# A change to a kernel

A Trainium2 kernel in raw Bass. Each change is traced through the code before it is run; then its result is given, and at the end why.

## The inputs

From the reference program:

~~~python
kernel_name = 'mk_cond_seq_d4_seqx_r4_331e31'
~~~

The reference program's inputs, by name, type and shape:

~~~text
x: float32 [16, 256, 256]
cond_1024: float32 [16, 256]
mask_BxS_bk0: bool [16, 256]
L0_cond_W_mod: float32 [256, 1536]
L0_cond_b_mod: float32 [1536]
L0_cond_W_qkv: float32 [256, 3072]
L0_cond_W_out: float32 [1024, 256]
L0_cond_b_out: float32 [256]
L0_cond_W1: float32 [256, 1024]
L0_cond_b1: float32 [1024]
L0_cond_W2: float32 [1024, 256]
L0_cond_b2: float32 [256]
L1_cond_norm1_w: float32 [256]
L1_cond_film1_w: float32 [256, 512]
L1_cond_film1_b: float32 [512]
L1_cond_q_w: float32 [256, 256]
L1_cond_q_b: float32 [256]
L1_cond_k_w: float32 [256, 256]
L1_cond_k_b: float32 [256]
L1_cond_v_w: float32 [256, 256]
L1_cond_v_b: float32 [256]
L1_cond_proj_w: float32 [256, 256]
L1_cond_proj_b: float32 [256]
L1_cond_norm2_w: float32 [256]
L1_cond_film2_w: float32 [256, 512]
L1_cond_film2_b: float32 [512]
L1_cond_mlp_w1: float32 [256, 1024]
L1_cond_mlp_b1: float32 [1024]
L1_cond_mlp_w2: float32 [1024, 256]
L1_cond_mlp_b2: float32 [256]
L2_cond_qkv_w: float32 [256, 768]
L2_cond_proj_w: float32 [256, 256]
L2_cond_proj_b: float32 [256]
L2_cond_fc1_w: float32 [256, 1024]
L2_cond_fc1_b: float32 [1024]
L2_cond_fc2_w: float32 [1024, 256]
L2_cond_fc2_b: float32 [256]
L2_cond_ada1_w: float32 [256, 256]
L2_cond_ada1_b: float32 [256]
L2_cond_ada2_w: float32 [256, 1536]
L2_cond_ada2_b: float32 [1536]
L3_cond_W_ada: float32 [256, 256]
L3_cond_b_ada: float32 [256]
L3_cond_ln1_g: float32 [256]
L3_cond_ln1_b: float32 [256]
L3_cond_Wqkv: float32 [3072, 256]
L3_cond_qn_g: float32 [64]
L3_cond_qn_b: float32 [64]
L3_cond_kn_g: float32 [64]
L3_cond_kn_b: float32 [64]
L3_cond_Wout: float32 [256, 1024]
L3_cond_mlp_g: float32 [256]
L3_cond_mlp_b: float32 [256]
L3_cond_Wgate: float32 [8, 256]
L3_cond_fc1s: float32 [8, 1024, 256]
L3_cond_b1s: float32 [8, 1024]
L3_cond_fc2s: float32 [8, 256, 1024]
L3_cond_b2s: float32 [8, 256]
~~~

## The kernel

This version passes the check below. Parts that the changes do not touch are left out, as marked.

~~~python
import math
from contextlib import ExitStack, contextmanager
import numpy as np
import concourse.bass as bass
from concourse import mybir
F32 = mybir.dt.float32
F32R = mybir.dt.float32r
U8 = mybir.dt.uint8
U32 = mybir.dt.uint32
I32 = mybir.dt.int32
ALU = mybir.AluOpType
ACT = mybir.ActivationFunctionType
AX = mybir.AxisListType
P = 128
B, N, D = 16, 256, 256
TT = N // P
KD = D // P
TILES = B * TT
MLP = 1024
MC = MLP // P
E = 8
CAP = B * N // E
SC = CAP // P
# ... lines 24 to 30 left out
COL_AT = {}
# ... lines 32 to 36 left out
NROW = 3584
# ... lines 38 to 40 left out
NGATE = 8
@contextmanager
def semaphores(nc, g, prefix):
    ctx, made = ExitStack(), []
    def sem(name):
        made.append(ctx.enter_context(nc.semaphore(f"{prefix}_{name}")))
        return made[-1]
# ... lines 48 to 55 left out
        sb = lambda n, s, d=F32: ctx.enter_context(nc.sbuf_tensor(f"c_{n}", s, d))
# ... lines 57 to 62 left out
        rows_b, raw = sb("rows", [B, NROW]), sb("raw", [B, 1536])
        gates = sb("gates", [B, NGATE, D])
# ... lines 65 to 67 left out
        rest_in, stored, made, silu_done, h_done, h1_done = (sem(n) for n in ("rest_in", "stored", "made", "silu", "h", "h1_done"))
        ada_done, row_done, film_done, col_done = sem("ada_done"), sem("row_done"), sem("film_done"), sem("col_done")
        cleared, raw_done, gate_done, gain_done, moved_done, mod_done = (
            sem(n) for n in ("cleared", "raw_done", "gate_done", "gain_done", "moved_done", "mod_done"))
# ... lines 72 to 180 left out
            V.tensor_copy(scales("L3a"), wide("L3_cond_ln1_g")).then_inc(mod_done, 1)
            dve.wait_ge(moved_done, 1)
            V.tensor_tensor(shifts("L3a"), moved[:], wide("L3_cond_ln1_b"), ALU.add).then_inc(mod_done, 1)
# ... lines 184 to 189 left out
def split_weights(nc, engines, stage, sems, pieces, centre=None):
    sp, act, dve = engines
    landed, hi_done, lo_done = sems
    flat = lambda ap: ap if len(ap.shape) == 2 else ap.rearrange("p c n -> p (c n)")
    like = lambda ap, hi: ap if len(hi.shape) == 2 else ap.rearrange("p (c n) -> p c n", n=hi.shape[2])
    def sync_share():
        for n, (src, hi, lo, c) in enumerate(pieces):
            if n >= 2:
                sp.wait_ge(lo_done, n - 1)
            w = flat(hi).shape[-1]
            sp.dma_start(like(stage[:, n % 2, 0:w], hi), src).then_inc(landed[n % 2], 16)
    def scalar_share():
        for n, (src, hi, lo, c) in enumerate(pieces):
            w = flat(hi).shape[-1]
            if c:
                act.wait_ge(centre[1], 2 * sum(x[3] for x in pieces[:n]) + 2)
            act.wait_ge(landed[n % 2], 16 * (n // 2 + 1))
            nc.scalar.activation(flat(hi), stage[:, n % 2, 0:w], ACT.Copy).then_inc(hi_done, 1)
    def vector_share():
        seen = 0
        for n, (src, hi, lo, c) in enumerate(pieces):
            w = flat(hi).shape[-1]
            if c:
                means, steps = centre
                dve.wait_ge(landed[n % 2], 16 * (n // 2 + 1))
                heads = stage[:, n % 2, 0:w].rearrange("p (h d) -> p h d", d=64)
                if seen:
                    dve.wait_ge(steps, 2 * seen)
                nc.vector.tensor_reduce(means[:], heads, AX.X, ALU.add).then_inc(steps, 1)
                dve.wait_ge(steps, 2 * seen + 1)
                mb = means[:].unsqueeze(2).to_broadcast([P, w // 64, 64])
                nc.vector.scalar_tensor_tensor(heads, mb, -1.0 / 64, heads, ALU.mult, ALU.add).then_inc(steps, 1)
                seen += 1
            dve.wait_ge(hi_done, n + 1)
            if lo is None:
                dve.sem_inc(lo_done, 1)
                continue
            nc.vector.tensor_tensor(flat(lo), stage[:, n % 2, 0:w], flat(hi).bitcast(F32), ALU.subtract).then_inc(lo_done, 1)
# ... lines 228 to 230 left out
        self.nc, self.dve, self.nm, self.n, self.s, self.bufs, self.g, self.eps = nc, dve, nm, n, s, bufs, g, eps
    def take(self, i, outs, gate, ready):
        nc, dve, s, (y, y2, stats, mv, ve, rstd, y_bias) = self.nc, self.dve, self.s, self.bufs
# ... lines 234 to 250 left out
        nc, dve, s, n, (y, y2, stats, mv, ve, rstd, y_bias) = self.nc, self.dve, self.s, self.n, self.bufs
# ... lines 252 to 262 left out
        nc, dve, s, n, (y, y2, stats, mv, ve, rstd, y_bias) = self.nc, self.dve, self.s, self.n, self.bufs
# ... lines 264 to 278 left out
def head256(nc, t, g, nm):
    with semaphores(nc, g, nm) as sem, ExitStack() as ctx:
        sb = lambda n, s, d=F32: ctx.enter_context(nc.sbuf_tensor(f"{nm}_{n}", s, d))
# ... lines 282 to 286 left out
        raw = sb("raw", [P, 4, KD * D])
        w_hi, w_lo = sb("w_hi", [P, 4, KD * D], F32R), sb("w_lo", [P, 4, KD * D], F32R)
        pair = lambda n: [w[:, n, :].rearrange("p (k n) -> p k n", n=D) for w in (w_hi, w_lo)]
        wq, wk, wv, wo = (pair(n) for n in range(4))
# ... lines 291 to 298 left out
        mx, nmx, total, share = sb("mx", [P, TT]), sb("nmx", [P, TT]), sb("total", [P, TT]), sb("share", [P, TT])
        prob, prob_t = sb("prob", [P, TT, N]), sb("prob_t", [P, TT, N])
        o = [sb(f"o{j}", [P, KD, N], F32R) for j in range(2)]
        scale = D ** -0.5
# ... lines 303 to 305 left out
        diag_done, spread_done, v_row_done = sem("diag"), sem("spread"), sem("v_row_done")
# ... lines 307 to 324 left out
            def gated_wait(s, val):
                pool.wait_ge(s, val)
                pool.sem_inc(passed, 1)
# ... lines 328 to 497 left out
        def _(dve):
            V = nc.vector
            tile = lambda n: g["x"][:, bass.ds(n, 1), :].squeeze(1)
            column = lambda row, j: g["mod"][:, row, bass.ds(j, 1)]
            def moments(j, first):
                if not first:
# ... lines 504 to 509 stand in the diff
                    V.bn_aggr(mv[:, tt, :], stats[:, tt, :]).then_inc(aggr_done, 1)
# ... lines 511 to 523 left out
            def x_low(j):
                dve.wait_ge(xhi_done, j + 1)
                V.tensor_tensor(xt[1][:], xm[:], xt[0][:].bitcast(F32), ALU.subtract).then_inc(xlo_done, 1)
# ... lines 527 to 558 left out
            def o_low(j):
                dve.wait_ge(ohi_done, j + 1)
                V.tensor_tensor(o[1][:].rearrange("p c n -> p (c n)"), o_ps[:], o[0][:].rearrange("p c n -> p (c n)").bitcast(F32),
                                ALU.subtract).then_inc(olo_done, 1)
            def body(i, first, more, more2, more3):
# ... lines 564 to 570 left out
                if more:
# ... lines 572 to 582 stand in the diff
            modulate(0, True)
            x_low(0)
            for n in range(4):
                dve.wait_ge(whi_done, n + 1)
# ... lines 587 to 596 stand in the diff
            dve.wait_ge(v_row_done, 1)
# ... lines 598 to 600 left out
            body(B - 3, False, True, True, False)
# ... lines 602 to 607 stand in the diff
    cols = g["cols"]
    col = lambda n: cols[:, COL_AT[n]:COL_AT[n] + 1]
    with semaphores(nc, g, nm) as sem, ExitStack() as ctx:
        sb = lambda n, s, d=F32: ctx.enter_context(nc.sbuf_tensor(f"{nm}_{n}", s, d))
# ... lines 612 to 615 left out
        turns = st_ps[0] + st_ps[1]
# ... lines 617 to 623 stand in the diff
        xt = [sb(f"xt{j}", [P, KD, N], F32R) for j in range(2)]
# ... lines 625 to 627 left out
        mx, shift = sb("mx", [P, 2, 2, TT]), sb("shift", [P, 4, 2, TT, 64], F32R)
# ... lines 629 to 634 left out
        if qknorm:
            raw = g["raw"]
            o_raw = raw[:, PAIRS:U, :]
            sq = prob[:, 0:2, :, :].rearrange("p s h n -> p (s h) n")
# ... lines 639 to 645 stand in the diff
            gate, y = sb("gate", [P, 2, D]), sb("y", [P, TT, D])
        landed, v_landed, o_landed = ([sem(f"{x}{n}") for n in range(size)] for x, size in (("landed", 8), ("vland", 2), ("oland", 2)))
        hi_done, lo_done, pre, made, spread_in, spread_done = (sem(x) for x in (
            "hi_done", "lo_done", "pre", "made", "spread_in", "spread_done"))
# ... lines 650 to 653 left out
        s_done, mx_done, shift_done, half_done, st_done, p_done = (sem(x) for x in ("s", "mx", "shift", "half", "st", "p"))
        pv_done, sums_done, o_done = sem("pv"), sem("sums"), sem("o")
        rsum_done, rsum_hi_done, both_done, halves_done = sem("rsum"), sem("rsum_hi"), sem("both"), sem("halves")
        over_done, on_done, ohi_done, olo_done = sem("over"), sem("on"), sem("ohi"), sem("olo")
# ... lines 658 to 669 stand in the diff
                    pieces.append((t[nm + name][k * P:(k + 1) * P, at], v[:, j, 512 * k:512 * k + 512] if half else prob[:, j, k, :],
# ... lines 671 to 674 left out
        spread32, spread_q32 = (o_raw[:, 2 * j:2 * j + 2, :].rearrange("p c n -> p (c n)") for j in range(2))
        SPREADS = 128 + 64 * qknorm
        @block.sync
        def _(sp):
            for n, (src, dst, _, _) in enumerate(pieces):
                sp.dma_start(dst, src).then_inc(landed[n], 16)
            for k in range(KD):
                sp.dma_start(v_stage[k], t[nm + "_wv"][k * P:(k + 1) * P, :]).then_inc(v_landed[k], 16)
# ... lines 683 to 687 left out
            heads = t["spread_" + nm][0:2 * U, :]
# ... lines 689 to 717 left out
        def _(pool):
            def gated_wait(s, val):
                pool.wait_ge(s, val)
                pool.sem_inc(passed, 1)
# ... lines 722 to 724 left out
            def tail(j):
                gated_wait(gate_in, 32 * j + 32)
                gated_wait(xn_done, j + 1)
                tiles, row = g["x"][:, bass.ds(j * TT, TT), :], gate[:, 1, :]
# ... lines 729 to 731 left out
            nc.gpsimd.tensor_tensor(neg64[:], g["neg_ident"][:, 0:64], g["neg_ident"][:, 64:128], ALU.add).then_inc(pre, 1)
# ... lines 733 to 786 left out
        def _(act):
# ... lines 788 to 888 left out
            if qknorm:
                nc.scalar.preload_act_table_set("natural_log_exp_and_others")
# ... lines 891 to 900 stand in the diff
                A(wv[0][:, k, :], v_stage[k], ACT.Copy).then_inc(wv_hi, 1)
            act.wait_ge(spread_in, SPREADS)
            ins = A(spread[:], spread32, ACT.Copy)
            if qknorm:
                ins = A(spread_q[:], spread_q32, ACT.Copy)
                act.wait_ge(consts, 1)
            ins.then_inc(spread_done, 1)
            act.wait_ge(spread_done, 1)
# ... lines 909 to 916 left out
        def _(pe):
# ... lines 918 to 939 left out
            def project(j, n):
# ... lines 941 to 943 left out
                for tt in range(TT):
                    for h in range(2):
                        c, at = 2 * n + h, h * N + tt * P
                        last = three(o_ps[:, tt * D:(tt + 1) * D], [o[:, n % 2, at:at + P] for o in (o_hi, o_lo)],
                                     [w[:, c, :] for w in wo], c == 0 and tt == 0, c == U - 1)
                last.then_inc(out_done, 1)
# ... lines 950 to 956 stand in the diff
                    for part, w in ((0, wq), (1, wk)):
# ... lines 958 to 1163 left out
                sums(2, True)
# ... lines 1165 to 1171 stand in the diff
            with pe.Fori(1, B - 1) as i:
# ... lines 1173 to 1181 left out
        def _(dve):
# ... lines 1183 to 1207 left out
            def x_low(j):
                dve.wait_ge(xhi_done, j + 1)
                V.tensor_tensor(xt[1][:], xm, xt[0][:].bitcast(F32), ALU.subtract).then_inc(xlo_done, 1)
# ... lines 1211 to 1223 left out
            def o_low(j, n):
                dve.wait_ge(ohi_done, PAIRS * j + n + 1)
                V.tensor_tensor(o_lo[:, n % 2, :], o32[:, n % 2, :], o_hi[:, n % 2, :].bitcast(F32), ALU.subtract).then_inc(olo_done, 1)
# ... lines 1227 to 1341 left out
            if qknorm:
                V.memset(eps_col[:], EPS).then_inc(consts, 1)
            V.tensor_reduce(low_row[:], g["ident"][:].rearrange("p (q r) -> p q r", r=32)[:, :, PAIRS:2 * PAIRS], AX.XY, ALU.add).then_inc(rows_made, 1)
# ... lines 1345 to 1349 left out
            x_low(0)
# ... lines 1351 to 1370 stand in the diff
            with dve.Fori(1, B - 1) as i:
# ... lines 1372 to 1375 left out
            for n in range(PAIRS):
                over(B - 1, n)
                o_low(B - 1, n)
# ... lines 1379 to 1387 stand in the diff
        st_ps = [[pb(f"st{j}{h}") for h in range(2)] for j in range(2)]
        s_ps = [pb("s0"), pb("s1")]
# ... lines 1390 to 1418 stand in the diff
        pv_done, o_done, sums_done = sem("pv"), sem("o"), sem("sums")
        rsum_done, rsum_hi_done, rsum_lo_done = sem("rsum"), sem("rsum_hi"), sem("rsum_lo")
        over_done, on_done, ohi_done, olo_done, out_done = (sem(x) for x in ("over", "on", "ohi", "olo", "out"))
# ... lines 1422 to 1453 stand in the diff
            clear_used(sp, g)
        @block.gpsimd
        def _(pool):
            G = nc.gpsimd
            def gated_wait(s, val):
                pool.wait_ge(s, val)
                pool.sem_inc(passed, 1)
            def tokens(i):
                G.tensor_copy(xn[:], g["x"][:, bass.ds(i * TT, TT), :]).then_inc(xn_done, 1)
# ... lines 1463 to 1488 stand in the diff
                tiles, gate = g["x"][:, bass.ds(j * TT, TT), :], lambda k: gates[:, k, bass.ds(j, 1), :].to_broadcast([P, TT, D])
                G.tensor_tensor(tiles, tiles, gate(1), ALU.add).then_inc(xh_done, 1)
                gated_wait(ve_done, j + 1)
                G.tensor_tensor(rstd[:], ve[:], g["mhalf"][:, 0:TT], ALU.pow).then_inc(rstd_done, 1)
# ... lines 1493 to 1497 left out
                G.tensor_tensor(y2[:], y2[:], gate(0), ALU.mult).then_inc(y_step, 1)
                gated_wait(y_step, 3 * j + 2)
                gated_wait(xh_done, j + 1)
                G.tensor_tensor(tiles, tiles, y2[:], ALU.add).then_inc(y_step, 1)
# ... lines 1502 to 1520 left out
        def _(act):
            A = nc.scalar.activation
# ... lines 1523 to 1534 left out
            def body(i, first, final):
                for u in range(U):
                    for w in (2 * u, 2 * u + 1):
                        for h in range(2):
                            act.wait_ge(st_done, 4 * U * i + 2 * w + h + 1)
                            A(prob[:, 2 * (w % 2) + h, :], st_ps[w % 2][h][:], ACT.Exp, scale=0.25).then_inc(p_done, 1)
                    if u == 0:
                        act.wait_ge(vps_done, i + 1)
                        A(v[:, :, :, 0:16], v_ps[:].rearrange("p (t h d) -> p t h d", t=TT, d=16), ACT.Copy).then_inc(v_done, 1)
# ... lines 1544 to 1553 left out
                    if u % 2:
# ... lines 1555 to 1569 stand in the diff
            with act.Fori(1, B - 1) as i:
# ... lines 1571 to 1576 left out
        def _(pe):
# ... lines 1578 to 1630 left out
            def body(i, first, final):
# ... lines 1632 to 1653 left out
                for u in range(U):
                    slot = U * i + u
                    ahead, beyond = not final or u < U - 1, not final or u < U - 2
# ... lines 1657 to 1706 left out
                    if u == 2:
# ... lines 1708 to 1715 stand in the diff
                qk(c, c)
# ... lines 1717 to 1720 left out
            pe.wait_ge(mx_done, 4)
# ... lines 1722 to 1731 stand in the diff
# ... lines 1732 to 1737 left out
        def _(dve):
            V = nc.vector
            def x_low(j):
                dve.wait_ge(xhi_done, j + 1)
                V.tensor_tensor(xt[1][:].rearrange("p k n -> p (k n)"), xt_ps[:], xt[0][:].rearrange("p k n -> p (k n)").bitcast(F32),
                                ALU.subtract).then_inc(xlo_done, 1)
# ... lines 1744 to 1752 left out
            def o_low(j, n):
                dve.wait_ge(ohi_done, PIECES * j + n + 1)
                V.tensor_tensor(o_lo[:, n, :], o32[:, n, :], o_hi[:, n, :].bitcast(F32), ALU.subtract).then_inc(olo_done, 1)
# ... lines 1756 to 1782 left out
            def body(i, first, final):
                for u in range(U):
                    slot = U * i + u
                    ahead = not final or u < U - 1
# ... lines 1787 to 1807 left out
                    if u == 0 and not final:
# ... lines 1809 to 1824 stand in the diff
# ... lines 1825 to 1834 left out
            for n in range(PIECES):
                o_low(B - 1, n)
            take(B - 1)
            moments(B - 1)
# ... lines 1839 to 1845 stand in the diff
        sb = lambda n, s, d=F32: ctx.enter_context(nc.sbuf_tensor(f"{nm}_{n}", s, d))
        pb = lambda n: ctx.enter_context(nc.psum_tensor(f"{nm}_{n}", [P, 512], F32))
# ... lines 1848 to 1851 left out
        stage = sb("stage", [P, 2, 1024])
        xn, xm = sb("xn", [P, T4, D]), sb("xm", [P, KD, NN])
        xt = [sb(f"xt{j}", [P, KD, NN], F32R) for j in range(2)]
        stats, mv = sb("stats", [P, T4, 6]), sb("mv", [P, T4, 2])
# ... lines 1856 to 1863 stand in the diff
# ... lines 1864 to 1868 left out
        pieces = []
# ... lines 1870 to 1881 left out
        def _(sp):
            loader(sp=sp)[0]()
            if gated:
                at = GATE_AT[nm]
                for bb in range(BB):
                    for j in range(2):
                        sp.dma_start(gate[:, bb, j, :], t["gate_rows"][at + j, bb, :].partition_broadcast(P)).then_inc(gate_in, 16)
            else:
# ... lines 1890 to 1895 stand in the diff
                    for bb in range(BB):
                        for j in range(2):
                            sp.dma_start(gate[:, bb, j, :], t["gate_rows"][at + j, bass.ds(BB * i + BB + bb, 1), :]
                                         .squeeze(0).partition_broadcast(P)).then_inc(gate_in, 16)
            clear_used(sp, g)
        @block.gpsimd
        def _(pool):
            def gated_wait(s, val):
                pool.wait_ge(s, val)
                pool.sem_inc(passed, 1)
            def token_rstd(j):
                if norm:
                    gated_wait(ve_done, j + 1)
                    nc.gpsimd.tensor_tensor(rstd[:], ve[:], g["mhalf"][:, 0:T4], ALU.pow).then_inc(rstd_done, 1)
            token_rstd(0)
            def rstd_out(i):
                gated_wait(ve2_done, i + 1)
                nc.gpsimd.tensor_tensor(rstd2[:], ve2[:], g["mhalf"][:, 0:T4], ALU.pow).then_inc(rstd2_done, 1)
            def body(i, first, more):
# ... lines 1915 to 1918 left out
                gated_wait(gate_in, gates_in(i) if gated else 16)
                gated_wait(xn_done, i + 1)
                tiles = g["x"][:, bass.ds(i * T4, T4), :]
                if gated:
                    shaped = tiles.rearrange("p (b t) d -> p b t d", t=TT)
                    row = gate[:, :, 1, :].unsqueeze(2).to_broadcast([P, BB, TT, D])
                else:
# ... lines 1926 to 1931 stand in the diff
            if late:
                rstd_out(IT - 1)
        @block.scalar
        def _(act):
            b1 = COL_AT[{"L0m": "L0_cond_b1", "L1m": "L1_cond_mlp_b1", "L2m": "L2_cond_fc1_b"}[nm]]
            def x_hi(j):
                act.wait_ge(xm_done, j + 1)
                nc.scalar.activation(xt[0][:], xm[:], ACT.Copy).then_inc(xhi_done, 1)
            x_hi(0)
            loader(act=act)[1]()
            def body(i, more):
                for m in range(MC):
                    act.wait_ge(up_done, MC * i + m + 1)
                    if m >= 2:
                        act.wait_ge(hlo_done, MC * i + m - 1)
                    nc.scalar.activation(h32[:, m % 2, :], up_ps[m % 2][:], ACT.Gelu,
# ... lines 1948 to 1958 stand in the diff
# ... lines 1959 to 1970 left out
            pe.wait_ge(lo_done, KD)
# ... lines 1972 to 1994 left out
        def _(dve):
# ... lines 1996 to 2046 left out
            def body(i, first, more):
                for m in range(MC):
                    dve.wait_ge(hhi_done, MC * i + m + 1)
                    V.tensor_tensor(h[1][:, m, :], h32[:, m % 2, :], h[0][:, m, :].bitcast(F32), ALU.subtract)\
                        .then_inc(hlo_done, 1)
                    if m == 3 and more:
                        normalise(i + 1)
                    if late and not first and m == 1:
# ... lines 2055 to 2062 stand in the diff
                dve.sem_inc(down_free, 1)
                if not late:
# ... lines 2065 to 2080 left out
def route(nc, t, g, out, moe):
    with semaphores(nc, g, "r") as sem, ExitStack() as ctx:
        sb = lambda n, s, d=F32: ctx.enter_context(nc.sbuf_tensor(f"r_{n}", s, d))
# ... lines 2084 to 2101 left out
        centred, ex, gates = (sb(n, [P, TILES, E]) for n in ("centred", "ex", "gates"))
# ... lines 2103 to 2114 left out
        const_in, made, ready, wide_made, shifts_made = (sem(n) for n in ("const", "made", "ready", "wide_made", "shifts_made"))
        tp_done, xt_dve, xt_act, lg_done, lgs_done, back_done = (sem(n) for n in ("tp", "xt_dve", "xt_act", "lg", "lgs", "back"))
        gates_done, gt_done, chain = sem("gates"), sem("gt"), sem("chain")
# ... lines 2118 to 2144 left out
                nc.gpsimd.tensor_copy(shifts[0:LOW, j, LOW * j:LOW * (j + 1)], g["ident"][0:LOW, 0:LOW]).then_inc(shifts_made, 1)
# ... lines 2146 to 2209 left out
                    last = nc.tensor.transpose(back_ps[h][:, tt * P:(tt + 1) * P], lgs[:, h, tt * P:(tt + 1) * P], g["ident"][:])
# ... lines 2211 to 2229 left out
            nc.tensor.transpose(thr_ps[:, 0:P], thr_wide[:].bitcast(F32), g["ident"][:]).then_inc(thr_done, 1)
# ... lines 2231 to 2267 left out
            step(V.tensor_reduce(same[:], g["ident"][:].rearrange("p (t e) -> p e t", e=E), AX.X, ALU.add))
# ... lines 2269 to 2387 left out
    nm = "moe"
    with semaphores(nc, g, nm) as sem, ExitStack() as ctx:
        sb = lambda n, s, d=F32: ctx.enter_context(nc.sbuf_tensor(f"{nm}_{n}", s, d))
# ... lines 2391 to 2403 left out
        b2, y, y2 = sb("b2", [P, D]), sb("y", [P, SC, D]), sb("y2", [P, SC, D])
# ... lines 2405 to 2428 left out
            def gated_wait(s, val):
                pool.wait_ge(s, val)
                pool.sem_inc(passed, 1)
# ... lines 2432 to 2605 left out
def program(nc, t, out, stop=None):
    with ExitStack() as ctx:
        sb = lambda n, s, d=F32: ctx.enter_context(nc.sbuf_tensor(n, s, d))
        sem = lambda n: ctx.enter_context(nc.semaphore(n))
        g = {"x": sb("x_sb", [P, TILES, D]), "cols": sb("cols_sb", [P, NCOL]), "mod": sb("mod_sb", [P, NMOD, B + 2]),
             "ident": sb("ident_sb", [P, P]), "ones": sb("ones", [P, P]), "ones_r": sb("ones_r", [P, P], F32R),
# ... lines 2612 to 2614 left out
             "used": [], "used_ctx": ExitStack()}
        early_out = sem("early_out")
        conditioning(nc, t, g)
# ... lines 2618 to 2631 stand in the diff
# ... lines 2632 to 2647 left out
def _laid_out(np, inputs):
# ... lines 2649 to 2666 left out
    wv = np.zeros((256, 16, 32), np.float32)
    wv[:, :, 0:16] = w[:, 512:768].reshape(256, 16, 16)
    h["L2a_wv"] = wv.reshape(256, 512)
    wo = np.zeros((16, 32, 256), np.float32)
# ... lines 2671 to 2702 left out
    for n, heads, width in (("L0a", 16, 64), ("L1a", 1, 256), ("L2a", 16, 32), ("L3a", 16, 64)):
        wide = np.zeros((P, heads * width), np.float32)
# ... lines 2705 to 2720 left out
~~~

## The check

Each version is built for the chip and then run in the instruction-level simulator with its race detector on. The run must end, and the outputs must be finite and agree with the reference within bounds. A version can fail by a data race, a semaphore race, a deadlock, NaN or inf, wrong values, a read of memory that it has not written, or a refusal by the build. The simulator fills memory that was never written with NaN and refuses most reads of bytes that still belong to an earlier tile. The race detector takes semaphore waits and drains, with what follows from them, as order. Queue order serves between TensorE's matmuls and transposes, except in the row-tile case below; on another engine it does not order a compute instruction's write after an earlier compute instruction's read, whatever the distance. It also counts as data races, when nothing orders them, two engines on one PSUM bank and 32-partition quadrant, reads included; two matmuls from different row tiles of one tiling mode into one bank and quadrant; and two Pool instructions in which different Q7 cores both read or both write the same 16 partitions, the cores being counted from each operand's start partition. A wait on an engine's compute instruction covers its earlier compute instructions. Most reads of SBUF or PSUM bytes last written under another tensor's name are refused, padding included.

## Change 1, to the kernel above

~~~diff
--- before.py
+++ after.py
@@ -504,6 +504,7 @@
                     dve.wait_ge(rstd_done, j)
                 for tt in range(TT):
                     V.bn_stats(stats[:, tt, :], tile(j * TT + tt)).then_inc(stats_done, 1)
+            def mean_square(j):
                 for tt in range(TT):
                     dve.wait_ge(stats_done, TT * j + tt + 1)
                     dve.sem_inc(passed_dve, 1)
@@ -572,11 +573,15 @@
                     qk_low(i + 1, 1)
                 if more2:
                     modulate(i + 2, False)
-                    x_low(i + 2)
-                o_low(i)
                 if more3:
                     moments(i + 3, False)
+                if more2:
+                    x_low(i + 2)
+                if more3:
+                    mean_square(i + 3)
+                o_low(i)
             moments(0, True)
+            mean_square(0)
             for c in range(KD):
                 b = COL_AT["L1_cond_v_b"] + c
                 V.tensor_scalar(v_diag[:, c, :], g["ident"][:], cols[:, b:b + 1], None, ALU.mult).then_inc(diag_done, 1)
@@ -587,10 +592,12 @@
                 V.tensor_tensor(w_lo[:, n, :], raw[:, n, :], w_hi[:, n, :].bitcast(F32), ALU.subtract).then_inc(wlo_done, 1)
                 if n == 1:
                     moments(1, False)
+                    mean_square(1)
             qk_low(0, 0)
             qk_low(0, 1)
             modulate(1, False)
             moments(2, False)
+            mean_square(2)
             x_low(1)
             dve.wait_ge(spread_done, 1)
             V.tensor_copy(v_row[:], pt_ps[:, 0:D]).then_inc(v_row_done, 1)
@@ -602,6 +609,47 @@
             body(B - 2, False, True, False, False)
             body(B - 1, False, False, False, False)
             residual(B - 1)
+def heads64_ahead(nc, t, g, sem):
+    g["ahead"] = ExitStack()
+    sb = lambda n, s, d=F32: g["ahead"].enter_context(nc.sbuf_tensor(n, s, d))
+    wq, wk = ([sb(f"L3a_{n}{j}", [P, KD, 1024], F32R) for j in range(2)] for n in ("wq", "wk"))
+    means, raw = sb("L3a_means", [P, 8, 8]), g["raw"]
+    landed = [sem(f"L3a_w_in{n}") for n in range(8)]
+    summed, centred, w_hi, w_lo = (sem(f"L3a_{x}") for x in ("w_sum", "w_mid", "w_hi", "w_lo"))
+    pieces = []
+    for half in range(2):
+        for name, w in (("L3a_wq", wq), ("L3a_wk", wk)):
+            for k in range(KD):
+                at = slice(512 * half, 512 * half + 512)
+                pieces.append((t[name][k * P:(k + 1) * P, at], raw[:, len(pieces), :], w[0][:, k, at], w[1][:, k, at]))
+    def sync_share(sp):
+        for n, (src, dst, _, _) in enumerate(pieces):
+            sp.dma_start(dst, src).then_inc(landed[n], 16)
+    def gpsimd_share(pool):
+        pass
+    def scalar_share(act, m):
+        if m:
+            act.wait_ge(centred, m)
+            nc.scalar.activation(pieces[m - 1][2], pieces[m - 1][1], ACT.Copy).then_inc(w_hi, 1)
+        if m == MC:
+            act.wait_ge(w_hi, MC)
+    def vector_share(dve, m):
+        V = nc.vector
+        if m < MC:
+            src = pieces[m][1]
+            heads = src.rearrange("p (h d) -> p h d", d=64)
+            dve.wait_ge(landed[m], 16)
+            V.tensor_reduce(means[:, m, :], heads, AX.X, ALU.add).then_inc(summed, 1)
+            dve.wait_ge(summed, m + 1)
+            V.scalar_tensor_tensor(heads, means[:, m, :].unsqueeze(2).to_broadcast([P, 8, 64]), -1.0 / 64, heads,
+                                   ALU.mult, ALU.add).then_inc(centred, 1)
+        if m:
+            dve.wait_ge(w_hi, m)
+            V.tensor_tensor(pieces[m - 1][3], pieces[m - 1][1], pieces[m - 1][2].bitcast(F32), ALU.subtract).then_inc(w_lo, 1)
+        if m == MC:
+            dve.wait_ge(w_lo, MC)
+    g["h64"] = (wq, wk)
+    return sync_share, gpsimd_share, scalar_share, vector_share
 def heads64(nc, t, g, nm):
     qknorm, gated = nm == "L3a", nm == "L0a"
     U, VP, PAIRS, EPS = 8, 4, 4, 1e-5
@@ -617,7 +665,8 @@
         v_bank = lambda n: ((turns[3], turns[1]) if qknorm else (turns[0], turns[1]))[n] if n < 2 else ((sum_ps, o_ps) if qknorm else (o_ps, sum_ps))[n - 2]
         qk_bank = lambda c: turns[(c if c < 6 else 2 * c - 5) % 4 if qknorm else c % 4]
         scale_bank = lambda u: turns[(2, 0, 2, 0, 2, 3, 0, 1)[u]]
-        wq, wk, wv = ([sb(f"{n}{j}", [P, KD, 1024], F32R) for j in range(2)] for n in ("wq", "wk", "wv"))
+        wq, wk = g["h64"] if qknorm else ([sb(f"{n}{j}", [P, KD, 1024], F32R) for j in range(2)] for n in ("wq", "wk"))
+        wv = [sb(f"wv{j}", [P, KD, 1024], F32R) for j in range(2)]
         wo = [sb(f"wo{j}", [P, U, D], F32R) for j in range(2)]
         spread = sb("spread", [P, U * P], F32R)
         sum_sel, neg64 = sb("sum_sel", [P, PAIRS, 32]), sb("neg64", [P, 64])
@@ -639,7 +688,7 @@
             lnv, rstdq = prob[:, 3, 0, :], prob[:, 3, 1, :]
             rq = [sb("rq", [P, 512], F32R)[:], shift[:, 2:4, :, :, :].rearrange("p s h t q -> p (s h t q)")]
             spread_q = sb("spread_q", [P, U * P], F32R)
-            means, eps_col = sb("means", [P, 8, 8]), sb("eps_col", [P, 1])
+            eps_col = sb("eps_col", [P, 1])
         else:
             o_raw = sb("o_raw", [P, PAIRS, 512])[:]
         if gated:
@@ -658,12 +707,12 @@
         out_done, taken, gate_in, xh_done, ep_done = (sem(x) for x in ("out", "taken", "gate_in", "xh", "ep"))
         passed, passed_dve = sem("passed"), sem("passed_dve")
         if qknorm:
-            summed, centred, consts = sem("summed"), sem("centred"), sem("consts")
+            consts = sem("consts")
             raw_done, sq_done, var_done, lnv_done, rstdq_done, rqhi_done, rqlo_done = (
                 sem(x) for x in ("raw", "sq", "var", "lnv", "rstdq", "rqhi", "rqlo"))
             scale_done, qn_done = sem("scale"), sem("qn")
         pieces = []
-        for half in range(2):
+        for half in range(2 * gated):
             for j, (name, w) in enumerate((("_wq", wq), ("_wk", wk))):
                 for k in range(KD):
                     at = slice(512 * half, 512 * half + 512)
@@ -891,10 +940,7 @@
             x_hi(0)
             act.wait_ge(rows_made, 2)
             for n, (_, src, hi, _) in enumerate(pieces):
-                if qknorm:
-                    act.wait_ge(centred, n + 1)
-                else:
-                    act.wait_ge(landed[n], 16)
+                act.wait_ge(landed[n], 16)
                 A(hi, src, ACT.Copy).then_inc(hi_done, 1)
             for k in range(KD):
                 act.wait_ge(v_landed[k], 16)
@@ -950,7 +996,7 @@
             rows = lambda h: slice(64 * h, 64 * h + 64)
             def body(i, first, final):
                 def qk(c, j=i):
-                    if first and c == 4:
+                    if gated and first and c == 4:
                         pe.wait_ge(lo_done, 8)
                     if c >= 4:
                         pe.wait_ge(sq_done if qknorm else qklo_done, U * j + ((1, 2, 4, 6)[c - 4] if qknorm else c - 3))
@@ -1165,7 +1211,8 @@
             transposes(0)
             pe.wait_ge(pre, 2)
             pe.wait_ge(made, 2 + 2 * PAIRS)
-            pe.wait_ge(lo_done, 4)
+            if gated:
+                pe.wait_ge(lo_done, 4)
             body(0, True, False)
             pe.wait_ge(spread_done, 1)
             pe.wait_ge(wo_done, 2)
@@ -1351,20 +1398,8 @@
             def remainder(n):
                 dve.wait_ge(hi_done, n + 1)
                 V.tensor_tensor(pieces[n][3], pieces[n][1], pieces[n][2].bitcast(F32), ALU.subtract).then_inc(lo_done, 1)
-            for n, (_, src, _, _) in enumerate(pieces):
-                if qknorm:
-                    heads = src.rearrange("p (h d) -> p h d", d=64)
-                    dve.wait_ge(landed[n], 16)
-                    V.tensor_reduce(means[:, n, :], heads, AX.X, ALU.add).then_inc(summed, 1)
-                    dve.wait_ge(summed, n + 1)
-                    V.scalar_tensor_tensor(heads, means[:, n, :].unsqueeze(2).to_broadcast([P, 8, 64]), -1.0 / 64, heads,
-                                           ALU.mult, ALU.add).then_inc(centred, 1)
-                    if n:
-                        remainder(n - 1)
-                else:
-                    remainder(n)
-            if qknorm:
-                remainder(7)
+            for n in range(len(pieces)):
+                remainder(n)
             dve.wait_ge(pre, 2)
             body(0, True, False)
             dve.wait_ge(wo_done, 2)
@@ -1379,9 +1414,96 @@
             take(B - 1)
             if gated:
                 add(B - 1)
+def heads16_ahead(nc, t, g, sem):
+    nm, U = "L2a", 4
+    g["ahead"] = ExitStack()
+    sb = lambda n, s, d=F32: g["ahead"].enter_context(nc.sbuf_tensor(n, s, d))
+    MASK_HIGH, MASK_LOW = float(2 ** 100), float(2 ** 77)
+    stage = sb("L2a_stage", [P, 3072])
+    wq, wk = ([sb(f"L2a_{n}{j}", [P, KD, 16, 32], F32R) for j in range(2)] for n in ("wq", "wk"))
+    wv = [sb(f"L2a_wv{j}", [P, KD, 16, 16], F32R) for j in range(2)]
+    wo = [sb(f"L2a_wo{j}", [P, U, D], F32R) for j in range(2)]
+    spread, sum_sel = sb("L2a_spread", [P, U * P], F32R), sb("L2a_sum_sel", [P, 32])
+    spread32 = sb("L2a_spread32", [P, U * P])
+    aug_sel, aug, neg_r = sb("L2a_aug_sel", [P, P], F32R), sb("L2a_aug", [P, 512], F32R), sb("L2a_neg_r", [P, P], F32R)
+    mask_u8, masks = sb("L2a_mask_u8", [P, B, N], U8), sb("L2a_masks", [P, B, N])
+    v, mx = sb("L2a_v", [P, TT, 16, 32]), sb("L2a_mx", [P, 2, TT, P], F32R)
+    y_bias = sb("L2a_y_bias", [P, D])
+    landed = [sem(f"L2a_landed{n}") for n in range(7)]
+    w_hi, w_lo, made, zeroed, const_in = (sem(f"L2a_{x}") for x in ("w_hi", "w_lo", "made", "zeroed", "const_in"))
+    padded = lambda w, k: w[:, k, :, 1:17]
+    wide = lambda a, b: stage[:, a:b]
+    pieces = []
+    for n, (name, w) in enumerate((("_wq", wq), ("_wk", wk))):
+        for k in range(KD):
+            at = 256 * (2 * n + k)
+            flat = wide(at, at + 256)
+            pieces.append((t[nm + name][k * P:(k + 1) * P, :], flat, flat.rearrange("p (h d) -> p h d", d=16),
+                           padded(w[0], k), padded(w[1], k)))
+    for k in range(KD):
+        flat = wide(1024 + 512 * k, 1536 + 512 * k)
+        pieces.append((t[nm + "_wv"][k * P:(k + 1) * P, :], flat, flat.rearrange("p (h d) -> p h d", d=32)[:, :, 0:16],
+                       wv[0][:, k, :, :], wv[1][:, k, :, :]))
+    flat = wide(2048, 3072).rearrange("p (c n) -> p c n", n=D)
+    pieces.append((t[nm + "_wo"].rearrange("(c p) n -> p c n", p=P), flat, flat, wo[0][:], wo[1][:]))
+    def sync_share(sp):
+        for n, (src, dst, _, _, _) in enumerate(pieces):
+            sp.dma_start(dst, src).then_inc(landed[n], 16)
+        for at in (0, 64):
+            sp.dma_start(mask_u8[at:at + 1, :, :], t["mask"].bitcast(U8).partition_broadcast(1)).then_inc(const_in, 16)
+        sp.dma_start(y_bias[:], t["L2_cond_proj_b"].partition_broadcast(P)).then_inc(const_in, 16)
+        sp.wait_ge(zeroed, 1)
+        for u in range(U):
+            sp.dma_start(spread32[32 * u:32 * u + 4, :], t["spread_L2a"][4 * u:4 * u + 4, :]).then_inc(const_in, 16)
+    def gpsimd_share(pool):
+        G = nc.gpsimd
+        G.memset(spread32[:], 0.0).then_inc(zeroed, 1)
+        for tile in (wq[0], wq[1], wk[0], wk[1], aug_sel, aug, mx):
+            G.memset(tile[:].bitcast(F32), 0.0).then_inc(made, 1)
+        G.memset(masks[:], 0.0).then_inc(made, 1)
+        G.memset(v[:], 0.0).then_inc(made, 1)
+        pool.wait_ge(made, 9)
+        G.memset(masks[32:33, :, :], 1.0).then_inc(made, 1)
+        pool.wait_ge(made, 10)
+        G.memset(v[:, :, :, 16:17], 1.0).then_inc(made, 1)
+        pool.wait_ge(made, 11)
+        G.memset(aug[0:1, 0:N].bitcast(F32), 1.0).then_inc(made, 1)
+        pool.wait_ge(made, 12)
+        each = lambda row, c: aug_sel[row:row + 1, :].rearrange("o (h d) -> o h d", d=32)[:, :, c:c + 1].bitcast(F32)
+        for n, (row, c) in enumerate(((0, 17), (64, 17), (32, 0))):
+            G.memset(each(row, c), 1.0).then_inc(made, 1)
+            pool.wait_ge(made, 13 + n)
+        G.tensor_copy(neg_r[:], g["neg_ident"][:]).then_inc(made, 1)
+        G.tensor_copy(sum_sel[:, 0:4], g["ident"][:].rearrange("p (h d) -> p h d", d=32)[:, :, 16]).then_inc(made, 1)
+        G.tensor_copy(sum_sel[:, 4:32], g["ident"][:, 16:17].to_broadcast([P, 28])).then_inc(made, 1)
+        pool.wait_ge(made, 18)
+    def scalar_share(act, m):
+        A = nc.scalar.activation
+        if m < MC:
+            return
+        act.wait_ge(made, 9)
+        for n, (_, _, src, hi, lo) in enumerate(pieces):
+            act.wait_ge(landed[n], 16)
+            A(hi, src, ACT.Copy).then_inc(w_hi, 1)
+        act.wait_ge(const_in, 16 * 7)
+        A(masks[64:65, :, :], mask_u8[64:65, :, :], ACT.Copy, bias=-MASK_LOW, scale=MASK_LOW).then_inc(w_hi, 1)
+        A(spread[:], spread32[:], ACT.Copy).then_inc(w_hi, 1)
+        act.wait_ge(w_hi, 9)
+    def vector_share(dve, m):
+        V = nc.vector
+        if m < MC:
+            return
+        for n, (_, _, src, hi, lo) in enumerate(pieces):
+            dve.wait_ge(w_hi, n + 1)
+            V.tensor_tensor(lo, src, hi.bitcast(F32), ALU.subtract).then_inc(w_lo, 1)
+        dve.wait_ge(made, 9)
+        dve.wait_ge(const_in, 16 * 7)
+        V.tensor_scalar(masks[0:1, :, :], mask_u8[0:1, :, :], 1.0, MASK_HIGH, ALU.subtract, ALU.mult).then_inc(w_lo, 1)
+        dve.wait_ge(w_lo, 8)
+    g["h16"] = (wq, wk, wv, wo, spread, sum_sel, aug_sel, aug, neg_r, masks, v, mx, y_bias)
+    return sync_share, gpsimd_share, scalar_share, vector_share
 def heads16(nc, t, g):
     nm, U, PIECES, EPS, VW = "L2a", 4, 2, 1e-5, 512
-    MASK_HIGH, MASK_LOW = float(2 ** 100), float(2 ** 77)
     with semaphores(nc, g, nm) as sem, ExitStack() as ctx:
         sb = lambda n, s, d=F32: ctx.enter_context(nc.sbuf_tensor(f"{nm}_{n}", s, d))
         pb = lambda n: ctx.enter_context(nc.psum_tensor(f"{nm}_{n}", [P, 512], F32))
@@ -1390,29 +1512,17 @@
         o_ps, x_ps = pb("o"), pb("x")
         ring = st_ps[0] + st_ps[1]
         v_ps, xt_ps, over_ps, y_ps = ring[1], ring[2], ring[1:3], ring[3]
-        stage = sb("stage", [P, 3072])
-        wq, wk = ([sb(f"{n}{j}", [P, KD, 16, 32], F32R) for j in range(2)] for n in ("wq", "wk"))
-        wv = [sb(f"wv{j}", [P, KD, 16, 16], F32R) for j in range(2)]
-        wo = [sb(f"wo{j}", [P, U, D], F32R) for j in range(2)]
-        spread, sum_sel = sb("spread", [P, U * P], F32R), sb("sum_sel", [P, 32])
-        spread32 = sb("spread32", [P, U * P])
-        aug_sel, aug, neg_r = sb("aug_sel", [P, P], F32R), sb("aug", [P, 512], F32R), sb("neg_r", [P, P], F32R)
-        mask_u8, masks = sb("mask_u8", [P, B, N], U8), sb("masks", [P, B, N])
+        wq, wk, wv, wo, spread, sum_sel, aug_sel, aug, neg_r, masks, v, mx, y_bias = g["h16"]
         xn = sb("xn", [P, TT, D])
         xt = [sb(f"xt{j}", [P, KD, N], F32R) for j in range(2)]
         qk_hi, qk_lo = sb("qk_hi", [P, U, 512], F32R), sb("qk_lo", [P, U, 512], F32R)
-        v = sb("v", [P, TT, 16, 32])
-        mx = sb("mx", [P, 2, TT, P], F32R)
         prob = sb("prob", [P, 4, 512])
         o_raw, o32 = sb("o_raw", [P, PIECES, 512]), sb("o32", [P, PIECES, 512])
         o_hi, o_lo = sb("o_hi", [P, PIECES, 512], F32R), sb("o_lo", [P, PIECES, 512], F32R)
         rsum, rsum_hi, rsum_lo = sb("rsum", [P, N]), sb("rsum_hi", [P, N], F32R), sb("rsum_lo", [P, N], F32R)
         y, y2 = sb("y", [P, TT, D]), sb("y2", [P, TT, D])
         stats, mv, ve, rstd = sb("stats", [P, TT, 6]), sb("mv", [P, TT, 2]), sb("ve", [P, TT]), sb("rstd", [P, TT])
-        gates, y_bias = sb("gates", [P, 2, B, D]), sb("y_bias", [P, D])
-        landed = [sem(f"landed{n}") for n in range(7)]
-        w_hi, w_lo, made, cleared, mask_made, zeroed, const_in, spread_done = (sem(x) for x in (
-            "w_hi", "w_lo", "made", "cleared", "mask_made", "zeroed", "const_in", "spread"))
+        gates = sb("gates", [P, 2, B, D])
         xn_done, ln_done, xhi_done, xlo_done, aug_done = (sem(x) for x in ("xn", "ln", "xhi", "xlo", "aug"))
         qk_done, qkhi_done, qklo_done, vps_done, v_done = (sem(x) for x in ("qk", "qkhi", "qklo", "vps", "v"))
         s_done, mx_done, mxt_done, shift_done, st_done, p_done = (sem(x) for x in ("s", "mx", "mxt", "shift", "st", "p"))
@@ -1422,32 +1532,9 @@
         taken, stats_done, aggr_done, ve_done, rstd_done, y_step, xh_done = (sem(x) for x in (
             "taken", "stats", "aggr", "ve", "rstd", "y_step", "xh"))
         gate_in, passed, passed_dve = sem("gate_in"), sem("passed"), sem("passed_dve")
-        padded = lambda w, k: w[:, k, :, 1:17]
-        wide = lambda a, b: stage[:, a:b]
-        pieces = []
-        for n, (name, w) in enumerate((("_wq", wq), ("_wk", wk))):
-            for k in range(KD):
-                at = 256 * (2 * n + k)
-                flat = wide(at, at + 256)
-                pieces.append((t[nm + name][k * P:(k + 1) * P, :], flat, flat.rearrange("p (h d) -> p h d", d=16),
-                               padded(w[0], k), padded(w[1], k)))
-        for k in range(KD):
-            flat = wide(1024 + 512 * k, 1536 + 512 * k)
-            pieces.append((t[nm + "_wv"][k * P:(k + 1) * P, :], flat, flat.rearrange("p (h d) -> p h d", d=32)[:, :, 0:16],
-                           wv[0][:, k, :, :], wv[1][:, k, :, :]))
-        flat = wide(2048, 3072).rearrange("p (c n) -> p c n", n=D)
-        pieces.append((t[nm + "_wo"].rearrange("(c p) n -> p c n", p=P), flat, flat, wo[0][:], wo[1][:]))
         block = ctx.enter_context(nc.Block())
         @block.sync
         def _(sp):
-            for n, (src, dst, _, _, _) in enumerate(pieces):
-                sp.dma_start(dst, src).then_inc(landed[n], 16)
-            for at in (0, 64):
-                sp.dma_start(mask_u8[at:at + 1, :, :], t["mask"].bitcast(U8).partition_broadcast(1)).then_inc(const_in, 16)
-            sp.dma_start(y_bias[:], t["L2_cond_proj_b"].partition_broadcast(P)).then_inc(const_in, 16)
-            sp.wait_ge(zeroed, 1)
-            for u in range(U):
-                sp.dma_start(spread32[32 * u:32 * u + 4, :], t["spread_L2a"][4 * u:4 * u + 4, :]).then_inc(const_in, 16)
             at = GATE_AT[nm]
             for j in range(2):
                 sp.dma_start(gates[:, j, :, :], t["gate_rows"][at + j, :, :].partition_broadcast(P)).then_inc(gate_in, 16)
@@ -1463,26 +1550,6 @@
             def mask_rows(i):
                 G.tensor_copy(aug[:, N:2 * N], masks[:, bass.ds(i, 1), :].squeeze(1)).then_inc(aug_done, 1)
             tokens(0)
-            G.memset(spread32[:], 0.0).then_inc(zeroed, 1)
-            for tile in (wq[0], wq[1], wk[0], wk[1], aug_sel, aug, mx):
-                G.memset(tile[:].bitcast(F32), 0.0).then_inc(made, 1)
-            gated_wait(made, 7)
-            gated_wait(cleared, 2)
-            G.memset(v[:, :, :, 16:17], 1.0).then_inc(made, 1)
-            gated_wait(made, 8)
-            G.memset(aug[0:1, 0:N].bitcast(F32), 1.0).then_inc(made, 1)
-            gated_wait(made, 9)
-            G.memset(masks[32:33, :, :], 1.0).then_inc(made, 1)
-            gated_wait(made, 10)
-            each = lambda row, c: aug_sel[row:row + 1, :].rearrange("o (h d) -> o h d", d=32)[:, :, c:c + 1].bitcast(F32)
-            for n, (row, c) in enumerate(((0, 17), (64, 17), (32, 0))):
-                G.memset(each(row, c), 1.0).then_inc(made, 1)
-                gated_wait(made, 11 + n)
-            G.tensor_copy(neg_r[:], g["neg_ident"][:]).then_inc(made, 1)
-            G.tensor_copy(sum_sel[:, 0:4], g["ident"][:].rearrange("p (h d) -> p h d", d=32)[:, :, 16]).then_inc(made, 1)
-            G.tensor_copy(sum_sel[:, 4:32], g["ident"][:, 16:17].to_broadcast([P, 28])).then_inc(made, 1)
-            gated_wait(made, 16)
-            gated_wait(mask_made, 2)
             mask_rows(0)
             def finish(j):
                 gated_wait(gate_in, 32)
@@ -1555,15 +1622,6 @@
                         act.wait_ge(pv_done, PIECES * i + u // 2 + 1)
                         A(o_raw[:, u // 2, :], o_ps[:], ACT.Copy).then_inc(o_done, 1)
             x_hi(0)
-            act.wait_ge(made, 4)
-            for n, (_, _, src, hi, lo) in enumerate(pieces):
-                act.wait_ge(landed[n], 16)
-                A(hi, src, ACT.Copy).then_inc(w_hi, 1)
-            act.wait_ge(const_in, 16 * 7)
-            act.wait_ge(cleared, 1)
-            A(masks[64:65, :, :], mask_u8[64:65, :, :], ACT.Copy, bias=-MASK_LOW, scale=MASK_LOW).then_inc(mask_made, 1)
-            A(spread[:], spread32[:], ACT.Copy).then_inc(spread_done, 1)
-            act.wait_ge(made, 8)
             for c in range(3):
                 qk_high(c, c, c)
             body(0, True, False)
@@ -1708,8 +1766,6 @@
                         pe.wait_ge(o_done, PIECES * i + 1)
                     weighted(u)
             transposes(0)
-            pe.wait_ge(made, 16)
-            pe.wait_ge(w_lo, 4)
             pe.wait_ge(xlo_done, 1)
             pe.wait_ge(aug_done, 1)
             for c in range(3):
@@ -1722,10 +1778,7 @@
             max_rows(0)
             pe.wait_ge(qkhi_done, 2)
             scores(2, 2)
-            pe.wait_ge(w_lo, 6)
             body(0, True, False)
-            pe.wait_ge(w_lo, 7)
-            pe.wait_ge(spread_done, 1)
             with pe.Fori(1, B - 1) as i:
                 body(i, False, False)
             body(B - 1, False, True)
@@ -1809,16 +1862,7 @@
                         x_low(i + 1)
                     if u == 2 and not first:
                         take(i - 1)
-            V.memset(masks[:], 0.0).then_inc(cleared, 1)
-            V.memset(v[:], 0.0).then_inc(cleared, 1)
             x_low(0)
-            for n, (_, _, src, hi, lo) in enumerate(pieces):
-                dve.wait_ge(w_hi, n + 1)
-                V.tensor_tensor(lo, src, hi.bitcast(F32), ALU.subtract).then_inc(w_lo, 1)
-            dve.wait_ge(const_in, 16 * 7)
-            dve.wait_ge(cleared, 1)
-            V.tensor_scalar(masks[0:1, :, :], mask_u8[0:1, :, :], 1.0, MASK_HIGH, ALU.subtract, ALU.mult).then_inc(mask_made, 1)
-            dve.wait_ge(made, 7)
             for c in range(3):
                 qk_low(c, c, c)
                 if c < 2:
@@ -1839,7 +1883,7 @@
 BB = 2
 T4 = BB * TT
 NN = BB * N
-def mlp(nc, t, g, nm, norm, eps):
+def mlp(nc, t, g, nm, norm, eps, ahead=None):
     gated = nm != "L1m"
     late = nm == "L2m"
     with semaphores(nc, g, nm) as sem, ExitStack() as ctx:
@@ -1856,8 +1900,8 @@
         ve, ve2, rstd, rstd2 = sb("ve", [P, T4]), sb("ve2", [P, T4]), sb("rstd", [P, T4]), sb("rstd2", [P, T4])
         h32 = sb("h32", [P, 2, NN])
         h = [sb(f"h{j}", [P, MC, NN], F32R) for j in range(2)]
-        y, y2 = sb("y", [P, T4, D]), sb("y2", [P, T4, D])
-        gate, y_bias = sb("gate", [P, BB, 2, D]), sb("y_bias", [P, D])
+        y, y2 = sb("y", [P, T4, D]) if gated else None, sb("y2", [P, T4, D]) if late else None
+        gate, y_bias = sb("gate", [P, BB, 2, D]), sb("y_bias", [P, D]) if late else None
         landed = [sem("landed0"), sem("landed1")]
         hi_done, lo_done = sem("hi_done"), sem("lo_done")
         stats_done, aggr_done, ve_done, rstd_done, xn_done = (sem(x) for x in ("stats", "aggr", "ve", "rstd", "xn"))
@@ -1890,6 +1934,8 @@
                 sp.dma_start(gate[:, 0, 0, :], t["L1_cond_mlp_b2"].partition_broadcast(P)).then_inc(gate_in, 16)
             if nm == "L2m":
                 sp.dma_start(y_bias[:], t["L2_cond_fc2_b"].partition_broadcast(P)).then_inc(gate_in, 16)
+            if ahead:
+                ahead[0](sp)
             if gated:
                 with sp.Fori(0, IT - 1) as i:
                     sp.wait_ge(ep_done, i + 1)
@@ -1926,6 +1972,8 @@
                     shaped, row = tiles, gate[:, 0, 0, :].unsqueeze(1).to_broadcast([P, T4, D])
                 nc.gpsimd.tensor_tensor(shaped, shaped, row, ALU.add).then_inc(xh_done, 1)
             body(0, True, True)
+            if ahead:
+                ahead[1](pool)
             with pool.Fori(1, IT - 1) as i:
                 body(i, False, True)
             body(IT - 1, False, False)
@@ -1948,11 +1996,15 @@
                                          bias=g["cols"][:, b1 + m:b1 + m + 1]).then_inc(gelu_done, 1)
                     act.wait_ge(gelu_done, MC * i + m + 1)
                     nc.scalar.activation(h[0][:, m, :], h32[:, m % 2, :], ACT.Copy).then_inc(hhi_done, 1)
+                    if ahead and not more:
+                        ahead[2](act, m)
                 if more:
                     x_hi(i + 1)
             with act.Fori(0, IT - 1) as i:
                 body(i, True)
             body(IT - 1, False)
+            if ahead:
+                ahead[2](act, MC)
         @block.tensor
         def _(pe):
             mm = nc.tensor.matmul
@@ -2055,8 +2107,12 @@
                         res.moments(i - 1)
                     if late and not first and m == 5:
                         res.add(i - 1, the_gate)
+                    if ahead and not more:
+                        ahead[3](dve, m)
                 if more:
                     modulate(i + 1)
+                elif ahead:
+                    ahead[3](dve, MC)
                 dve.wait_ge(down_done, i + 1)
                 res.take(i, [(j, 1, p[:, 0:D].unsqueeze(1)) for j, p in enumerate(down_ps)],
                          lambda t0, k: gate[:, t0 // TT, 0, :].unsqueeze(1), (gate_in, gates_in(i)) if gated else (down_done, i + 1))
@@ -2618,14 +2674,16 @@
         phases = [("L0a", lambda: heads64(nc, t, g, "L0a")),
                   ("L0m", lambda: mlp(nc, t, g, "L0m", "layer", 1e-5)),
                   ("L1a", lambda: head256(nc, t, g, "L1a")),
-                  ("L1m", lambda: mlp(nc, t, g, "L1m", "rms", 1e-6)),
+                  ("L1m", lambda: mlp(nc, t, g, "L1m", "rms", 1e-6, heads16_ahead(nc, t, g, sem))),
                   ("L2a", lambda: heads16(nc, t, g)),
-                  ("L2m", lambda: mlp(nc, t, g, "L2m", None, 1e-5)),
+                  ("L2m", lambda: mlp(nc, t, g, "L2m", None, 1e-5, heads64_ahead(nc, t, g, sem))),
                   ("L3a", lambda: heads64(nc, t, g, "L3a"))]
         for name, phase in phases:
-            if name == "L3a":
+            if name == "L2m":
                 g.update(raw=sb("raw", [P, 8, 512]), first_w1_in=sem("first_w1_in"))
             phase()
+            if name in ("L2a", "L3a"):
+                g["ahead"].close()
             if stop == name:
                 with nc.Block() as block:
                     @block.sync
~~~

### Trace

1. The hunks in diff order.
- head256: `moments` splits into `moments` (bn_stats into `stats`) and `mean_square` (bn_aggr into `mv`). `body` is reordered to modulate, moments, x_low, mean_square, o_low, and the startup calls are doubled.
- `heads64_ahead` is new: 8 pieces through `raw`, `L3a_wq`/`L3a_wk`, `means`, and 12 semaphores.
- heads64: wq/wk come from `g["h64"]`, `pieces` is empty for L3a, and the `lo_done` waits are gated.
- `heads16_ahead` is new and holds the L2a weights, masks and constants. heads16 loses that setup and its waits.
- mlp: `y`, `y2`, `y_bias` become conditional; `ahead` hooks go on SP, Pool, ACT and DVE.
- program: the hooks are passed in, `raw` is allocated at L2m, and `g["ahead"]` closes after L2a and L3a.

2. head256: can `bn_aggr` into `mv` for i+3 overtake mean_square(i+2)'s reads of `mv`? On DVE, queue order does not settle a write after a read. `x_low(i + 2)` stands between them and has `dve.wait_ge(xhi_done, j + 1)`, with j=i+2. That needs ACT's x_hi(i+2), which needs modulate's output. The early bn_stats writes only `stats`, behind `dve.wait_ge(rstd_done, j)`. For j=3 this wants three rstd results, hence aggr of tile 2 finished. Startup order is unchanged: moments(2), mean_square(2), x_low(1). Trips B-3, B-2 and B-1 drop calls by flag in the same order. `o_low(i)` is merely later; nothing before it waits on it in the printed lines. The tail of `mean_square` is left out.

3. heads16_ahead, Pool counts. Seven memsets, then masks (8) and v (9); wait 9. masks[32] gives 10, the v column 11, aug 12, each followed by its wait. The three `each` rows give 13, 14, 15 with waits 13, 14, 15; three copies give 18 and `pool.wait_ge(made, 18)`. Is there a two-core clash? `masks[32:33]` starts at partition 32, so its core differs from the one that cleared that row. Wait 9 comes before it and wait 10 after it. The rows at 0, 64 and 32 have waits on both sides. No pair stays open.

4. heads16_ahead, other engines. SP gives const_in 2+1+4 = 7 DMAs, and both ACT and DVE wait `16 * 7`. ACT waits `made` 9 before writing the zeroed wq[0]/wk[0] and masks[64]. w_hi reaches 7+1+1 = 9, as waited. DVE writes `lo` after w_hi n+1, which follows ACT's wait on 9, so the zeroing of wq[1]/wk[1] is covered. w_lo reaches 7+1 = 8, as waited. spread32 is cleared, then `sp.wait_ge(zeroed, 1)`, then the DMAs land, then ACT reads it: covered.

5. Can the L1m hooks deadlock? SP waits for `zeroed`, which Pool gives after `body(0, True, True)`. The gate_in that this body needs was issued by SP before the hook, and L1m has no SP loop. Pool's share needs nothing from ACT or DVE. ACT runs its share after its last gelu; DVE's wait on w_hi comes after m=7's hlo. ACT waits on DVE only for hlo_done, already given. No cycle.

6. L2m interleave, last trip. At m=0 DVE reduces, waits summed 1, centres to 1; ACT does nothing. At m=1 ACT waits centred 1 and gives w_hi 1; DVE centres to 2 and waits w_hi 1. At m=4 ACT waits centred 4, given by DVE at m=3, and DVE waits w_hi 4. At MC ACT waits centred 8 and w_hi 8, and DVE waits w_hi 8 and w_lo 8. Does ACT's gelu at m wait for hlo that DVE withholds? It asks for hlo m-1, given before DVE's share at m-2 finishes. That share needs w_hi m-2 from ACT's trip m-2, already run. No cycle. The in-place centring is ordered by `summed`, and both readers follow `centred`.

7. First writes by name. `raw` keeps its name, and its pieces are fully DMA-written before the reduce. `masks`, `v`, `aug`, `mx`, `aug_sel` are fully memset. `sum_sel` is covered 0:4 and 4:32, and `y_bias` by a broadcast DMA. `mask_u8` is read only on rows 0 and 64, which are written. The padded weights are zeroed outside columns 1:17. Each engine's share ends in a wait on its own results, so they are complete before its block ends.

8. Do the removed waits in heads16 leave a reader uncovered? `made`, `w_lo`, `spread_done`, `cleared` and `mask_made` guarded data now completed in the L1m block. v's columns 0:16 are rewritten by ACT behind `vps_done`, and `gate_in` remains. Closed by the final waits of steps 3 and 4.

9. heads64 with empty pieces. ACT, PE and DVE users of lo_done/hi_done in the printed lines are gated or loop over `pieces`. `o_raw` aliases raw[:, 4:8], and its readers now finished in L2m. SP's lines between the v loads and the spread DMAs are left out, so whether one still names `lo_done` cannot be read.

10. Space in L1m. The ahead tensors are 12288+16384+4096+8192+2048+128+2048+512+2048+512+4096+16384+4096+2048+1024 = 75904 bytes. The mlp known part is stage 8192, xn 4096, xm 4096, xt 8192, h32 4096, h 32768, gate 4096 = 65536. Two weights at hi and lo would add 32768, for 98304. With x at 32768 and four 512-byte constants the sum is 209024, against about 208 KiB that the Trainium skill's SBUF page gives as usable. cols, mod and small tiles must fit in about 3,800 bytes; NCOL and NMOD are left out, so the total stays open. The dropped y, y2 and y_bias release 9216 bytes in L1m. L2m: 32768+256+16384 plus 107520 leaves ample room.

11. Does L1m touch `y`, now None? L1m's gate tile holds only [:, 0, 0, :], so a multiply by `gate[:, 1, 0]` would already have met unwritten bytes; the ungated path cannot be that product. The body of `take` is left out. Allocation nests: the ahead stack opens before mlp, and closes after the heads phase inside it. `raw` opens before the L3a stack. Names do not repeat, since heads16 and heads64 dropped theirs.

12. Forecast. No printed line yields a race or a cycle. The riskiest new access is DVE's and ACT's writes to masks rows beside Pool's memsets, closed by both waiting `made` 9. What remains open is the tight L1m space and the unseen SP lines in heads64. The expectation is a pass.

Verdict before the run: it passes the check (chance of passing: 72 in 100).

### Result

The version passed the check. It also gave the right result on a Trainium2 chip.

## Why change 1 passed

A near version deadlocked:

~~~text
DeadlockException: Deadlock detected!
simulate(): machine quiescent with 48 timeline(s) still parked — deadlock:
  core 0 I-13781: parked on SemWait { wait: SyncWait { sync_type: semaphore, id: 190, ant_name: Some("L2m_ep"), wait_mode: sem_ge_reg, wait_value: None, wait_reg: Some("SP_tmp_7601") }, receive_overhead_ns: 0 }
  core 0 I-7718: parked on SemWait { wait: SyncWait { sync_type: semaphore, id: 186, ant_name: Some("L2m_ve2"), wait_mode: sem_ge_imm, wait_value: Some(7), wait_reg: None }, receive_overhead_ns: 8 }
[cut]
~~~

From that version to this one:

~~~diff
--- before.py
+++ after.py
@@ -1935,4 +1935,6 @@
             if nm == "L2m":
                 sp.dma_start(y_bias[:], t["L2_cond_fc2_b"].partition_broadcast(P)).then_inc(gate_in, 16)
+            if ahead:
+                ahead[0](sp)
             if gated:
                 with sp.Fori(0, IT - 1) as i:
@@ -1942,6 +1944,4 @@
                             sp.dma_start(gate[:, bb, j, :], t["gate_rows"][at + j, bass.ds(BB * i + BB + bb, 1), :]
                                          .squeeze(0).partition_broadcast(P)).then_inc(gate_in, 16)
-            if ahead:
-                ahead[0](sp)
             clear_used(sp, g)
         @block.gpsimd
~~~

The easiest place to break is L2m's last trip, where the weight preparation shares DVE with the delayed epilogue of the previous trip. At m=0 DVE runs `ahead[3](dve, m)`, which parks on `dve.wait_ge(landed[m], 16)` until SP's first weight DMA lands. Only after that can DVE reach `if late and not first and m == 1:` with `res.moments(i - 1)`, then `res.add(i - 1, the_gate)` at m == 5.

SP's gate loop waits `sp.wait_ge(ep_done, i + 1)`. TILES = 32 and T4 = 4 tiles per trip give eight trips, so its last wait is for 7, the epilogue of trip 6, which `late` runs inside trip 7.

This version puts `if ahead:` / `ahead[0](sp)` before that loop. All eight DMAs are issued without depending on an epilogue; the landing buffer is `raw`, opened before the phase.

The near version issued them after the loop. DVE then waits for SP's DMA, while SP waits for an epilogue that DVE has yet to run. The message shows SP parked on `L2m_ep`, by a register value, and an instruction, likely Pool's `gated_wait(ve2_done, i + 1)`, parked on `L2m_ve2` at 7: trip 6's moments never came. DVE's own wait is not in the printed part. The rule, that a wait must not stand ahead of what enables it, comes from the code.

The trace in hindsight. The forecast was right. Step 6 decided it, but only in part: it ran the ACT and DVE counts correctly and closed with "No cycle" without following `landed` to SP. Step 5 examined SP, but for L1m, which has no such loop. The L2m order of the SP hook and the `ep_done` loop was not tested, and step 12 named the masks rows as riskiest.

Step 7: "Each engine's share ends in a wait on its own results" is false. SP's share ends in DMA starts; ACT and DVE wait for them through `landed` and `const_in`.

Steps 2, 9 and 11 leaned on left-out lines; step 11's `gate[:, 1, 0]` was inferred from the printed `gate[:, t0 // TT, 0, :]`, with the body of `take` unseen. The pass settles step 10's open space total (the build fits), step 9's unseen SP lines and step 11's None buffers.

To carry over. When DMA starts are added beside a loop that waits on an epilogue, and that epilogue is delayed into the next trip, check whether the engine running it first waits for those DMAs; if so, they must not stand behind the loop's wait for that epilogue on the same engine.
